# Rescheduling of the Vector, Pool and Tensor engine work inside each supertile of the fast attention path: mask extraction, adjacency checks and loads, epilogue steps, and row-group transposes

A Trainium2 kernel in raw Bass, reviewed for correctness before it was run.

## The reference

~~~python
import numpy as np
import jax
import jax.numpy as jnp
def _softmax(x, axis=-1):
    return jax.nn.softmax(x, axis=axis)
def _gelu(x):
    return jax.nn.gelu(x, approximate=True)
def _silu(x):
    return jax.nn.silu(x)
def _sigmoid(x):
    return jax.nn.sigmoid(x)
def _layernorm(x, axis=-1, eps=1e-05):
    m = jnp.mean(x, axis=axis, keepdims=True)
    v = jnp.var(x, axis=axis, keepdims=True)
    return (x - m) / jnp.sqrt(v + eps)
def _scatter_add(tgt, idx, src, axis=0):
    return tgt.at[idx].add(src)
def _segment_sum(src, seg, n):
    return jax.ops.segment_sum(src, seg, n)
kernel_name = 'mk_adj_resnorm_d2_adj_r2_2f5a1f'
def setup_inputs(seed: int=0):
    np.random.seed(seed)
    _w = jnp.asarray
    def _rec_inputs():
        import jax
        import jax.numpy as jnp
        _gk = jax.random.key(seed)
        x = -9.806e-05 + 1 * jax.random.normal(jax.random.fold_in(_gk, 1), (4096, 64), jnp.float32)
        _a = jax.random.bernoulli(jax.random.fold_in(_gk, 2), 0.000488281, (4096, 4096))
        _a = jnp.logical_or(_a, jnp.swapaxes(_a, -1, -2))
        _a = jnp.logical_or(_a, jnp.eye(4096, dtype=bool))
        adj = _a.astype(jnp.int32)
        return (x, adj)
    x, adj = _rec_inputs()
    def _L0_gnn_setup():
        import jax, jax.numpy as jnp
        import numpy as np
        N = 4096
        D = 64
        NEG_INF = -9000000000000000.0
        LEAKY_SLOPE = 0.01
        key = jax.random.key(seed)
        k1, k2, k3 = jax.random.split(key, 3)
        h = jax.random.normal(k1, (N, D), dtype=jnp.float32)
        adj = jax.random.randint(k2, (N, N), 0, 2, dtype=jnp.int32)
        bound = float(np.sqrt(6.0 / (2 * D + 1)))
        a = jax.random.uniform(k3, (2 * D, 1), dtype=jnp.float32, minval=-bound, maxval=bound)
        return {'h': h, 'adj': adj, 'a': a}
    _L0_gnn_all = _L0_gnn_setup()
    _L0_gnn_in = {k: v for k, v in _L0_gnn_all.items() if k in ('a',)}
    del _L0_gnn_all
    def _L1_gnn_setup():
        import jax, jax.numpy as jnp
        import numpy as np
        ALPHA = 0.2
        NEG_INF = -9000000000000000.0
        key = jax.random.key(seed)
        k1, k2, k3, k4 = jax.random.split(key, 4)
        N, F_IN, F_OUT = (512, 64, 64)
        h = jax.random.normal(k1, (N, F_IN), dtype=jnp.float32)
        adj = jax.random.randint(k2, (N, N), 0, 2, dtype=jnp.int32)
        lim_W = 1.414 * np.sqrt(6.0 / (F_IN + F_OUT))
        W = jax.random.uniform(k3, (F_IN, F_OUT), minval=-lim_W, maxval=lim_W, dtype=jnp.float32)
        lim_a = 1.414 * np.sqrt(6.0 / (2 * F_OUT + 1))
        a = jax.random.uniform(k4, (2 * F_OUT, 1), minval=-lim_a, maxval=lim_a, dtype=jnp.float32)
        return {'h': h, 'adj': adj, 'W': W, 'a': a}
    _L1_gnn_all = _L1_gnn_setup()
    _L1_gnn_in = {k: v for k, v in _L1_gnn_all.items() if k in ('W', 'a')}
    del _L1_gnn_all
    return {'x': x, 'adj': adj, 'L0_gnn_a': _L0_gnn_in['a'], 'L1_gnn_W': _L1_gnn_in['W'], 'L1_gnn_a': _L1_gnn_in['a']}
def reference(x, adj, L0_gnn_a, L1_gnn_W, L1_gnn_a):
    import jax
    import jax.numpy as jnp
    def _L0_gnn_ref(h, adj, a):
        import jax, jax.numpy as jnp
        import numpy as np
        N = 4096
        D = 64
        NEG_INF = -9000000000000000.0
        LEAKY_SLOPE = 0.01
        a1 = a[:D, 0]
        a2 = a[D:, 0]
        src = h @ a1
        dst = h @ a2
        e = src[:, None] + dst[None, :]
        e = jnp.where(e > 0, e, LEAKY_SLOPE * e)
        e = jnp.where(adj > 0, e, NEG_INF)
        attention = jax.nn.softmax(e, axis=1)
        h_prime = attention @ h
        return h_prime
    def _L1_gnn_ref(h, adj, W, a):
        import jax, jax.numpy as jnp
        import numpy as np
        ALPHA = 0.2
        NEG_INF = -9000000000000000.0
        F_OUT = W.shape[1]
        Wh = h @ W
        a1, a2 = (a[:F_OUT, 0], a[F_OUT:, 0])
        e = (Wh @ a1)[:, None] + (Wh @ a2)[None, :]
        e = jax.nn.leaky_relu(e, negative_slope=ALPHA)
        scores = jnp.where(adj > 0, e, jnp.float32(NEG_INF))
        attention = jax.nn.softmax(scores, axis=1)
        h_prime = attention @ Wh
        return jax.nn.elu(h_prime)
    x = _layernorm(x + _L0_gnn_ref(x, adj, L0_gnn_a), axis=-1)
    x = _layernorm(x + _L1_gnn_ref(x, adj, L1_gnn_W, L1_gnn_a), axis=-1)
    return x
_drawn_inputs = setup_inputs
def setup_inputs(seed=0):
    import zlib
    import numpy as np
    out = dict(_drawn_inputs(seed))
    spreads = {}
    factors = {}
    for name, (base, spread) in spreads.items():
        noise = np.random.default_rng([zlib.crc32(name.encode()), seed]).standard_normal(out[name].shape)
        drawn = base * np.exp(spread * noise) if base else spread * noise
        out[name] = jnp.asarray(drawn.astype(out[name].dtype))
    for name, factor in factors.items():
        out[name] = (out[name] * factor).astype(out[name].dtype)
    return out
~~~

## The kernel before

This version passed the check below.

Parts that the change does not touch are left out, as marked.

~~~python
from contextlib import ExitStack
import concourse.bass as bass
from concourse import mybir
P = 128
N = 4096
F = 64
NQ = 8
TI = 4
KB = 8
NB = 4
ROWS = TI * P
KP = 2
NU = KB // KP
UW = KP * P
LEAD = 2
FD = F + 1
SPLIT = 3
WC = SPLIT * FD
SR = 4
MR = 2
SLOPE = (0.01, 0.2)
EPS = 1e-5
BELOW, ABOVE = -40.0, 20.0
LEAST = 1e-30
EDGE = 0x38383838
NOT_BINARY = 0xC7C7C7C7
EPI = (13, 17)
EARLY = 6
WEIGH = 4
ALU = mybir.AluOpType
ACT = mybir.ActivationFunctionType
AX = mybir.AxisListType
F32 = mybir.dt.float32
BF16 = mybir.dt.bfloat16
FP8 = mybir.dt.float8e4
I32 = mybir.dt.int32
U32 = mybir.dt.uint32
U16 = mybir.dt.uint16
U8 = mybir.dt.uint8
I8 = mybir.dt.int8
def fast_attention(nc, x, adj, a0, w1, a1, x1_dram, out, flag):
    with ExitStack() as ctx:
        def sb(name, shape, dt):
            return ctx.enter_context(nc.sbuf_tensor(name, shape, dt))
        def ps(name, shape, dt):
            return ctx.enter_context(nc.psum_tensor(name, shape, dt))
        def sem(name):
            return ctx.enter_context(nc.semaphore(name))
        mask_t = sb("mask_t", [P, NQ, KB, TI, P], U32)
        enc = sb("enc", [P, NU, TI, UW], F32)
        odd = sb("odd", [P, TI, UW], U32)
        neg = sb("neg", [P, SR, ROWS, NB], I8)
        pos = sb("pos", [P, MR, ROWS, NB], I8)
        wmov = sb("wmov", [P, KB * NB, 2 * WC], BF16)
        val = sb("val", [P, KB * NB, FD], F32)
        prod = sb("prod", [P, 2, NB, FD], F32)
        xt = sb("xt", [F, ROWS], F32)
        scr = sb("scr", [P, 2, 2 * TI * FD], F32)
        resid = sb("resid", [P, TI, F], F32)
        xout = sb("xout", [P, TI, F], F32)
        ident = sb("ident", [P, P], F32)
        ones = sb("ones", [P, P], F32)
        att0 = sb("att0", [P, 2, F], F32)
        att1 = sb("att1", [F, 2], F32)
        wl1 = sb("wl1", [F, 2 * F], F32)
        proj = sb("proj", [F, F + 2], F32)
        dcol = sb("dcol", [P, 2, KB * NB], F32)
        scol = sb("scol", [P, 2, NQ, TI], F32)
        scur = sb("scur", [P, TI], F32)
        dcen = sb("dcen", [P, KB * NB], F32)
        scen = sb("scen", [P, 2, NQ * TI], F32)
        bcol = sb("bcol", [P, 2, KB * NB], F32)
        acol = sb("acol", [P, 2, 2, NQ, TI], F32)
        stat = sb("stat", [P, 2], F32)
        gst = sb("gst", [2, 4], F32)
        lim = sb("lim", [P, 2, 2], F32)
        strange = sb("strange", [P, 1], F32)
        ok = sb("ok", [P, 2], F32)
        cmax = sb("cmax", [P, 2, 2], F32)
        meanv = sb("meanv", [P, F], F32)
        small = sb("small", [P, 6, TI], F32)
        bst = sb("bst", [P, TI, 6], F32)
        mv = sb("mv", [P, TI, 2], F32)
        def spare(q, half):
# ... lines 85 to 171 left out
        def later(count):
            return not isinstance(count, int) or count > 0
        def apart(eng, count):
            if not isinstance(count, int):
                eng.nop(nofuse=True)
        def is_first(q):
            return isinstance(q, int) and q == 0
        def is_last(q):
            return isinstance(q, int) and q == NQ - 1
        def all_supertiles(eng, body):
            for layer in range(2):
# ... lines 183 to 186 left out
                body(layer, NQ - 1)
        def ahead(layer, q, k, steps):
            if layer == 1 or is_last(q) and k + steps >= KB:
                return None
            return q + (k + steps) // KB, (k + steps) % KB
        def before(layer, q):
            if is_first(q):
                return None if layer == 0 else (0, NQ - 1, NQ - 1)
            return layer, q - 1, NQ * layer + q - 1
        def multiply(eng, ops, layer, g):
            n = NQ * layer + g
            cs = slice(NB * g, NB * g + NB)
            if layer == 1:
                eng.wait_ge(grp_set, 3 * (g + 1))
                eng.wait_ge(b_set, 4 if g < EARLY else 2 * (g - EARLY) + 6)
                eng.wait_ge(mm_done, KB * (NQ - 1) + g + 1)
            for side in range(2):
# ... lines 204 to 252 left out
        def epilogue_norm(eng, ops, layer, q, Q):
# ... lines 254 to 258 left out
            eng.wait_ge(done, end - 3)
            if ops is nc.gpsimd:
                ops.tensor_tensor(rstd, var, mhalf, ALU.pow).then_inc(done, 1)
            ops.tensor_tensor(numf, numf, wide(mv[:, :, 0], F), ALU.subtract).then_inc(done, 1)
# ... lines 263 to 275 left out
        def _(sp):
# ... lines 277 to 280 left out
            sp.dma_start(wl1[:, 0:F], w1).then_inc(w_landed, 16)
            def store(layer, q):
                sp.wait_ge(pdone[layer], EPI[layer] * (q + 1))
                sp.dma_start((x1_v if layer == 0 else out_v)[q], xout[:, :, :]).then_inc(stored, 16)
            def load_resid(layer, q):
                if layer == 1 and is_first(q):
                    sp.wait_ge(pdone[0], EPI[0] * NQ - 4)
                elif later(q):
                    sp.wait_ge(pdone[layer], EPI[layer] * q - 4)
                if layer == 1:
                    sp.wait_ge(stored, 16 * NQ)
                sp.dma_start(resid[:, :, :], (x_v if layer == 0 else x1_v)[q]).then_inc(res_landed, 16)
            def body(layer, q):
                if layer == 0:
                    load_resid(0, q)
                if before(layer, q) is not None:
                    store(*before(layer, q)[0:2])
                if layer == 1:
                    load_resid(1, q)
            all_supertiles(sp, body)
            store(1, NQ - 1)
            sp.wait_ge(stored, 16 * 2 * NQ)
        @block.gpsimd
        def _(pool):
            nc.gpsimd.memset(ident[:, :], 0.0).then_inc(ident_zero, 1)
            nc.gpsimd.memset(odd[:, :, :], 0).then_inc(odd_zero, 1)
            nc.gpsimd.memset(ones[:, :], 1.0).then_inc(ones_set, 1)
            nc.gpsimd.memset(mhalf, -0.5).then_inc(ones_set, 1)
            pool.wait_ge(ident_zero, 1)
            nc.gpsimd.affine_select(out=ident[:, :], in_=ident[:, :], compare_op=ALU.not_equal, fill=1.0,
                                    base=0, pattern=[[-1, P]], channel_multiplier=1).then_inc(ident_set, 1)
            nc.gpsimd.memset(val[:, :, F:FD], 1.0).then_inc(ones_col, 1)
            pool.wait_ge(ones_set, 2)
            def load_adj(q, u):
                if later(q):
                    pool.wait_ge(turned, KB * (q - 1) + KP * (u + 1))
                    pool.wait_ge(looked, NU * (q - 1) + u + 1)
                nc.gpsimd.dma_start(enc8[:, u, :, :], adj_v[q, u]).then_inc(adj_landed[u], 16)
            pool.wait_ge(val_landed, 16)
            for u in range(NU):
                load_adj(0, u)
            pool.wait_ge(val_set, 1)
            pool.wait_ge(ones_col, 1)
            pool.wait_ge(b_set, 2)
            multiply(pool, nc.gpsimd, 0, 0)
            pool.wait_ge(x_landed, 16)
            pool.wait_ge(a_landed, 16)
            nc.gpsimd.tensor_tensor(s_prod[:, TI:], x_all[:, TI:], att0[:, 0, :].unsqueeze(1)
                                    .broadcast_to([P, (NQ - 1) * TI, F]), ALU.mult).then_inc(s_mult, 1)
            for g in range(1, KB):
                multiply(pool, nc.gpsimd, 0, g)
            def body(layer, q):
                done = before(layer, q)
                stages = {0: epilogue_sums, 1: epilogue_empty_rows, 2: epilogue_divide, 4: epilogue_norm,
                          5: epilogue_end}
                loads = {0: (0,), 1: (1,), 3: (2,), 5: (3,)} if layer == 0 and not is_last(q) else {}
                groups = {}
                if layer == 0 and is_last(q):
                    groups = {6: (2, 3, 4)}
                if layer == 1 and is_first(q):
                    groups = {}
                for k in range(KB):
                    for u in loads.get(k, ()):
                        load_adj(q + 1, u)
                    for g in groups.get(k, ()):
                        multiply(pool, nc.gpsimd, 1, g)
                    if done is not None and k in stages:
                        stages[k](pool, nc.gpsimd, *done)
            for layer in range(2):
                for q in range(NQ):
                    body(layer, q)
            pool.wait_ge(pdone[1], EPI[1] * NQ - 3)
            nc.gpsimd.tensor_tensor(rstd, var, mhalf, ALU.pow).then_inc(pdone[1], 1)
        @block.scalar
        def _(act):
            act.dma_start(x_chunks.rearrange("p (k b) d -> p k (b d)", b=NB),
                          x.rearrange("(k p b) d -> p k (b d)", p=P, b=NB)).then_inc(val_landed, 16)
            act.dma_start(x_all[:, 0:TI], x_rows[:, 0:TI]).then_inc(x_first, 16)
            act.wait_ge(val_landed, 16)
            nc.scalar.copy(val[:, :, 0:F], x_chunks).then_inc(val_set, 1)
            act.dma_start(x_all[:, TI:], x_rows[:, TI:]).then_inc(x_landed, 16)
            act.wait_ge(wt_turned, 1)
            nc.scalar.copy(wl1[:, F:2 * F], pg[0:F, 0:F]).then_inc(wt_copied, 1)
            def exps_of_d(layer, c0, c1, n):
                act.wait_ge(dcen_set, n + 1)
                nc.scalar.activation(bcol[:, 0, c0:c1], dcen[:, c0:c1], ACT.Exp).then_inc(b_set, 1)
                nc.scalar.activation(bcol[:, 1, c0:c1], dcen[:, c0:c1], ACT.Exp, scale=SLOPE[layer])\
                    .then_inc(b_set, 1)
            def exps_of_s(layer):
                act.wait_ge(scen_set, 2 * (layer + 1))
                for side, scale in ((0, 1 - SLOPE[layer]), (1, SLOPE[layer] - 1)):
                    nc.scalar.activation(acol[:, layer, side, :, :].rearrange("p q t -> p (q t)"),
                                         scen[:, side, :], ACT.Exp, scale=scale).then_inc(a_set, 1)
            def round_parts(layer, g):
                w = wmov[:, NB * g:NB * g + NB]
                for lot in range(2):
                    for side in range(2):
                        c = side * WC + lot * FD
                        if lot == 0:
                            act.wait_ge(w_prod, 2 * (NQ * layer + g) + side + 1)
                        else:
                            act.wait_ge(w_vec, WEIGH * (NQ * layer + g) + side + 1)
                        nc.scalar.copy(w[:, :, c:c + FD], prod[:, side, :, :]).then_inc(w_act, 1)
            def elu(q):
                act.wait_ge(pdone[1], EPI[1] * q + 9)
                nc.scalar.activation(tmp[:, :, 0:F], tmp[:, :, 0:F], ACT.Exp).then_inc(elu_exp, 1)
            def body(layer, q):
                Q = NQ * layer + q
                done = before(layer, q)
                for k in range(KB):
                    u = KB * Q + k
# ... lines 392 to 401 left out
                    if layer == 0 and is_first(q):
                        if k > 0:
                            round_parts(0, k)
                        if k == 3:
                            exps_of_s(0)
                    if layer == 0 and is_last(q):
                        if k == 2:
                            exps_of_d(1, 0, NB * EARLY, 1)
                        if k >= 4:
                            round_parts(1, k - 4)
                    if layer == 1 and is_first(q):
# ... lines 413 to 418 left out
                        if k == 7:
                            round_parts(1, 7)
                    if done is not None and done[0] == 1 and k == 5:
                        elu(done[1])
                if layer == 1 and is_first(q):
# ... lines 424 to 429 left out
        def _(dve):
            def look(q, u):
                dve.wait_ge(adj_landed[u], 16 * (q + 1))
                if is_first(q) and u == 0:
                    dve.wait_ge(odd_zero, 1)
                else:
                    dve.wait_ge(looked, NU * q + u)
                nc.vector.scalar_tensor_tensor(odd[:, :, :], enc_words[:, u, :, :], NOT_BINARY, odd[:, :, :],
                                               ALU.bitwise_and, ALU.bitwise_or).then_inc(looked, 1)
            def extract(q, k):
                dve.wait_ge(turned, KB * q + k + 1)
                apart(dve, q)
# ... lines 442 to 495 left out
            def sum_parts(layer, q, Q):
# ... lines 497 to 500 left out
                for t in range(TI):
                    if t < TI - 1:
                        dve.wait_ge(acc_ready, (TI - 1) * Q + t + 1)
                    else:
                        dve.wait_ge(mm_done, KB * (Q + 1))
                    nc.vector.tensor_reduce(
                        part[:, t, :, :],
                        acc[t][:, 0:2 * WC].rearrange("p (s r c) -> p s c r", s=2, r=SPLIT),
                        AX.X, ALU.add).then_inc(acc_free, 1)
            def take_reciprocal(layer, q):
                dve.wait_ge(pdone[layer], EPI[layer] * q + 5)
                nc.vector.reciprocal(rden, den).then_inc(recips, 1)
            def take_stats(layer, q, Q):
                dve.wait_ge(pdone[layer], EPI[layer] * (q + 1) - 4)
                for t in range(TI):
# ... lines 516 to 518 left out
                for t in range(TI):
                    nc.vector.bn_aggr(mv[:, t, :], bst[:, t, :]).then_inc(bn_done, 1)
            def copy_turned(g):
                dve.wait_ge(rows_turned, g + 1)
                if later(g):
                    dve.wait_ge(projected, g)
                apart(dve, g)
                nc.vector.tensor_copy(xt[:, :], pg[0:F, :]).then_inc(xt_set, 1)
            def group_values(g):
                dve.wait_ge(projected, g + 1)
                v = pg[:, 0:NB * FD].rearrange("p (b c) -> p b c", c=FD)
                vv = val[:, :, :].rearrange("p (g b) c -> p g b c", b=NB)
                dd = dcol[:, 1, :].rearrange("p (g b) -> p g b", b=NB)
                nc.vector.tensor_copy(vv[:, g, :, 0:F], v[:, :, 0:F]).then_inc(grp_set, 1)
                nc.vector.tensor_copy(dd[:, g, :], v[:, :, F]).then_inc(grp_set, 1)
                nc.vector.tensor_copy(scol[:, 1, g, :], pg[:, NB * FD:NB * FD + TI]).then_inc(grp_set, 1)
            def sum_values():
                nc.vector.tensor_reduce(meanv[:, :], val[:, :, 0:F].rearrange("p c f -> p f c"), AX.X, ALU.add)\
                    .then_inc(mean_sum, 1)
            def find_limits(layer):
                dve.wait_ge(dcen_set, 4 if layer else 1)
                for i, op in enumerate((ALU.min, ALU.max)):
                    nc.vector.tensor_reduce(lim[:, i, layer:layer + 1], dcen[:, :], AX.X, op).then_inc(limits, 1)
            def judge():
                dve.wait_ge(looked, NU * NQ)
                nc.vector.tensor_reduce(strange[:, :], odd[:, :, :], AX.XY, ALU.max).then_inc(limits, 1)
                dve.wait_ge(limits, 5)
                nc.vector.tensor_scalar(lim[:, 0, :], lim[:, 0, :], BELOW, None, ALU.is_ge).then_inc(limits, 1)
                nc.vector.tensor_scalar(lim[:, 1, :], lim[:, 1, :], ABOVE, None, ALU.is_lt).then_inc(limits, 1)
                nc.vector.tensor_scalar(strange[:, :], strange[:, :], 0.0, None, ALU.is_le).then_inc(limits, 1)
                dve.wait_ge(limits, 8)
                nc.vector.tensor_reduce(ok[:, 0:1], lim[:, :, :].rearrange("p a b -> p (a b)"), AX.X, ALU.min)\
                    .then_inc(ok_set, 1)
                dve.wait_ge(ok_set, 1)
                nc.vector.tensor_tensor(ok[:, 0:1], ok[:, 0:1], strange[:, :], ALU.min).then_inc(ok_set, 1)
            def set_flag():
                dve.wait_ge(ok_turned, 1)
                nc.vector.tensor_reduce(ok[0:1, 1:2], pg[0:1, P:2 * P], AX.X, ALU.min).then_inc(ok_set, 1)
                dve.wait_ge(ok_set, 3)
                nc.vector.tensor_scalar(flag[0:1, 0:1], ok[0:1, 1:2], 0.5, None, ALU.is_lt).then_inc(flag_set, 1)
            def take_mean(layer):
                dve.wait_ge(mean_ps, layer + 1)
                nc.vector.tensor_scalar(meanv[:, :], pg[:, 0:F], 1.0 / N, None, ALU.mult).then_inc(mean_set, 1)
            dve.wait_ge(a_landed, 16)
            dve.wait_ge(val_landed, 16)
            nc.vector.tensor_tensor(d_prod, x_chunks, over_rows(att0[:, 1, :], NQ * TI), ALU.mult)\
                .then_inc(d_mult, 1)
            dve.wait_ge(d_mult, 1)
            nc.vector.tensor_reduce(dcol[:, 0, :], d_prod, AX.X, ALU.add).then_inc(d_set, 1)
            dve.wait_ge(w_landed, 16 * 3)
            nc.vector.tensor_copy(proj[:, 0:F], wl1[:, 0:F]).then_inc(proj_set, 1)
            dve.wait_ge(wa_ready, 1)
            nc.vector.tensor_copy(proj[:, F:F + 1], pg[0:F, F + 1:F + 2]).then_inc(proj_set, 1)
            nc.vector.tensor_copy(proj[:, F + 1:F + 2], pg[0:F, F:F + 1]).then_inc(proj_set, 1)
            dve.wait_ge(d_set, 1)
            find_max(0, KB * NB)
            dve.wait_ge(x_first, 16)
            nc.vector.tensor_tensor(s_prod[:, 0:TI], x_all[:, 0:TI], over_rows(att0[:, 0, :], TI), ALU.mult)\
                .then_inc(s_first, 1)
            spread_max(0)
            dve.wait_ge(s_first, 1)
            nc.vector.tensor_reduce(scol[:, 0, 0, :], s_prod[:, 0:TI], AX.X, ALU.add).then_inc(s_set, 1)
            take_max(0)
            dve.wait_ge(s_set, 1)
            set_scur(0, 0, 0)
            centre(0, 0, KB * NB)
            weigh(0, 0)
            extract(0, 0)
            extract(0, 1)
            def body(layer, q):
                Q = NQ * layer + q
                done = before(layer, q)
                for k in range(KB):
                    if done is not None and done[0] == 0 and k == (KB - 1 if layer == 0 else 5):
                        copy_turned(done[1])
                    if done is not None:
                        if k == 3:
                            take_reciprocal(*done[0:2])
                        if k == 7 and done[0] == 1:
                            take_stats(*done)
                    if layer == 0 and is_first(q) and k > 0:
                        weigh(0, k)
                    negative(layer, q, k)
                    positive(layer, q, k)
                    if layer == 0 and k % KP == 0:
                        look(q, k // KP)
                    if done is not None and k == 0:
                        sum_parts(*done)
                    if done is not None and done[0] == 0 and k == (4 if layer == 0 else 3):
                        take_stats(*done)
                    if layer == 1 and is_first(q) and k == 6:
                        group_values(NQ - 1)
                        dve.wait_ge(grp_set, 3 * NQ)
                        centre(1, NB * (EARLY + 1), NB * KB)
                        clip_s(1)
                        multiply(dve, nc.vector, 1, 7)
                        sum_values()
                        find_limits(1)
                        judge()
                        weigh(1, 7)
                    if ahead(layer, q, k, LEAD):
                        extract(*ahead(layer, q, k, LEAD))
                    if done is not None:
                        if layer == 0 and k == 7:
                            group_values(done[1])
                    if layer == 0 and is_first(q) and k == 2:
                        dve.wait_ge(s_mult, 1)
                        nc.vector.tensor_reduce(scol[:, 0, 1:, :].rearrange("p q t -> p (q t)"), s_prod[:, TI:],
                                                AX.X, ALU.add).then_inc(s_set, 1)
                        dve.wait_ge(s_set, 2)
                        clip_s(0)
                    if k == 2:
                        if not is_last(q):
                            set_scur(Q + 1, layer, q + 1)
                        elif layer == 0:
                            set_scur(NQ, 1, 0)
                    if layer == 0 and is_first(q):
                        if k == 5:
                            dve.wait_ge(val_set, 1)
                            sum_values()
                            find_limits(0)
                        if k == 7:
                            take_mean(0)
                    if layer == 0 and is_last(q):
                        if k == 0:
                            dve.wait_ge(grp_set, 3 * (NQ - 2))
                            find_max(1, NB * EARLY)
                        if k == 1:
                            spread_max(1)
                            take_max(1)
                            centre(1, 0, NB * EARLY)
                        if k in (3, 4):
                            multiply(dve, nc.vector, 1, k - 3)
                        if k >= 3:
                            weigh(1, k - 3)
                    if layer == 1 and is_first(q):
                        if k == 0:
                            dve.wait_ge(grp_set, 3 * (NQ - 1))
                            centre(1, NB * EARLY, NB * (EARLY + 1))
                            multiply(dve, nc.vector, 1, 5)
                            weigh(1, 5)
                        if k == 1:
                            multiply(dve, nc.vector, 1, 6)
                            weigh(1, 6)
                        if k == 7:
                            set_flag()
                            take_mean(1)
            all_supertiles(dve, body)
            last = (1, NQ - 1, 2 * NQ - 1)
            sum_parts(*last)
            epilogue_sums(dve, nc.vector, *last)
            epilogue_empty_rows(dve, nc.vector, *last)
            take_reciprocal(*last[0:2])
            epilogue_divide(dve, nc.vector, *last)
            take_stats(*last)
            epilogue_norm(dve, nc.vector, *last)
            epilogue_end(dve, nc.vector, *last)
        @block.tensor
        def _(pe):
            pe.wait_ge(ident_set, 1)
            pe.wait_ge(w_landed, 16 * 3)
            nc.tensor.transpose(pg[0:F, 0:F], wl1[:, 0:F], ident[0:F, 0:F]).then_inc(wt_turned, 1)
            pe.wait_ge(wt_copied, 1)
            nc.tensor.matmul(pg[0:F, F:F + 2], wl1[:, F:2 * F], att1[:, :], start=True, stop=True)\
                .then_inc(wa_ready, 1)
            def turn_masks(q, k):
                n = KB * q + k
                pe.wait_ge(adj_landed[k // KP], 16 * (q + 1))
                if later(n):
                    pe.wait_ge(masked, n)
                for t in range(TI):
                    ins = nc.tensor.transpose(tb[:, t, :], enc[:, k // KP, t, k % KP * P:(k % KP + 1) * P], ident[:, :])
                ins.then_inc(turned, 1)
            def spread_rows(Q, bank):
                pe.wait_ge(scur_set, Q + 1)
                if later(Q - 1):
                    pe.wait_ge(signs, KB * (Q - 1))
                for t in range(TI):
                    ins = nc.tensor.transpose(srcb[:, bank, t * P:(t + 1) * P], scur[:, t:t + 1].broadcast_to([P, P]),
                                              ident[:, :])
                ins.then_inc(spread, 1)
            def turn_stat(layer):
                pe.wait_ge(stat_set, layer + 1)
                nc.tensor.transpose(pg[0:1, 0:P], stat[:, 0:1], ident[:, :]).then_inc(stat_turned, 1)
            def spread_stat(layer):
                pe.wait_ge(gst_set, layer + 1)
                nc.tensor.matmul(pg[:, P:P + 1], ones[0:1, :], gst[0:1, 0:1], start=True, stop=True)\
                    .then_inc(max_spread, 1)
            def turn_group(g):
                pe.wait_ge(pdone[0], EPI[0] * (g + 1))
                pe.wait_ge(mean_set, 1)
                if later(g):
                    pe.wait_ge(grp_set, 3 * g)
                if is_last(g):
                    pe.wait_ge(cmax_set, 2)
                apart(pe, g)
                for t in range(TI):
                    ins = nc.tensor.transpose(pg[0:F, t * P:(t + 1) * P], xout[:, t, :], ident[:, :])
                ins.then_inc(rows_turned, 1)
            def project_group(g):
                pe.wait_ge(xt_set, g + 1)
                pe.wait_ge(proj_set, 3)
                for b in range(NB):
                    nc.tensor.matmul(pg[:, b * FD:(b + 1) * FD], xt[:, b:ROWS:NB], proj[:, 0:FD],
                                     start=True, stop=True)
                for t in range(TI):
                    c = NB * FD + t
                    ins = nc.tensor.matmul(pg[:, c:c + 1], xt[:, t * P:(t + 1) * P], proj[:, FD:FD + 1],
                                           start=True, stop=True)
                ins.then_inc(projected, 1)
            def products(layer, q, k):
                Q = NQ * layer + q
                u = KB * Q + k
                pe.wait_ge(poss, u + 1)
                apart(pe, q)
                if is_first(q):
                    pe.wait_ge(w_vec, WEIGH * (NQ * layer + k + 1))
                for t in range(TI):
                    if k == 0 and later(Q):
                        pe.wait_ge(acc_free, TI * (Q - 1) + t + 1)
                        apart(pe, q)
                    for b in range(NB):
                        c = NB * k + b
                        for side, m in enumerate((pos8[:, k % MR], neg8[:, k % SR])):
                            first = k == 0 and b == 0 and side == 0
                            last = k == KB - 1 and b == NB - 1 and side == 1
                            ins = nc.tensor.matmul(
                                acc[t][:, side * WC:(side + 1) * WC], m[:, t * P:(t + 1) * P, b],
                                wmov[:, c, side * WC:(side + 1) * WC], start=first, stop=last, skip_group_check=True)
                    if k == KB - 1 and t < TI - 1:
                        ins.then_inc(acc_ready, 1)
                ins.then_inc(mm_done, 1)
            def spread_mean(layer):
                pe.wait_ge(mean_sum, layer + 1)
                if layer == 0:
                    pe.wait_ge(cmax_set, 1)
                else:
                    pe.wait_ge(grp_set, 3 * NQ)
                nc.tensor.matmul(pg[:, 0:F], ones[:, :], meanv[:, :], start=True, stop=True).then_inc(mean_ps, 1)
            pe.wait_ge(ones_set, 2)
            pe.wait_ge(proj_set, 3)
            turn_stat(0)
            spread_stat(0)
            spread_rows(0, 0)
            turn_masks(0, 0)
            turn_masks(0, 1)
            def body(layer, q):
                Q = NQ * layer + q
                done = before(layer, q)
                for k in range(KB):
                    if ahead(layer, q, k, LEAD):
                        turn_masks(*ahead(layer, q, k, LEAD))
                    if layer == 0 and done is not None:
                        if k == 6:
                            turn_group(done[1])
                        if k == 7:
                            project_group(done[1])
                    if layer == 0 and is_first(q) and k == 6:
                        spread_mean(0)
                    if layer == 0 and is_last(q) and k == 1:
                        pe.wait_ge(grp_set, 3 * (NQ - 2))
                        turn_stat(1)
                        spread_stat(1)
                    if layer == 1 and is_first(q):
                        if k == 4:
                            turn_group(NQ - 1)
                        if k == 5:
                            project_group(NQ - 1)
                        if k == 7:
                            spread_mean(1)
                            pe.wait_ge(ok_set, 2)
                            nc.tensor.transpose(pg[0:1, P:2 * P], ok[:, 0:1], ident[:, :]).then_inc(ok_turned, 1)
                    if k == 3:
                        if not is_last(q):
                            spread_rows(Q + 1, (q + 1) % 2)
                        elif layer == 0:
                            spread_rows(NQ, 0)
                    products(layer, q, k)
            all_supertiles(pe, body)
def general_attention(nc, x, adj, a0, w1, a1, out):
    R = N // P
    G = R // TI
    NV = 10
    ROW_STEPS = (4, 8)
    with ExitStack() as ctx:
        def sb(name, shape, dt):
            return ctx.enter_context(nc.sbuf_tensor(name, shape, dt))
        def sem(name):
            return ctx.enter_context(nc.semaphore(name))
        xg = sb("g_x", [P, 2, R, F], F32)
        hg = sb("g_h", [P, R, F], F32)
        att = sb("g_att", [P, 2, 2, F], F32)
        wg = sb("g_w", [F, F], F32)
        ident = sb("g_ident", [P, P], F32)
        mhalf = sb("g_mhalf", [P, 1], F32)
        prod = sb("g_prod", [P, R, F], F32)
        s_col = sb("g_s", [P, R, 1], F32)
        d_col = sb("g_d", [P, R], F32)
        d_row = sb("g_d_row", [P, N], F32)
        adj_t = sb("g_adj", [P, N], I32)
        edge = sb("g_edge", [P, N], F32)
        e = sb("g_e", [P, N], F32)
        slope = sb("g_slope", [P, N], F32)
        pt = sb("g_pt", [P, 2, TI, P], F32)
        xc = sb("g_xc", [P, F], F32)
        xct = sb("g_xct", [F, P], F32)
        s_cur = sb("g_s_cur", [P, 1], F32)
        nmax = sb("g_nmax", [P, 1], F32)
        total = sb("g_total", [P, 1], F32)
        o = sb("g_o", [P, F], F32)
        low = sb("g_low", [P, F], F32)
        bst = sb("g_bst", [P, 6], F32)
        mv = sb("g_mv", [P, 2], F32)
        var = sb("g_var", [P, 1], F32)
        rstd = sb("g_rstd", [P, 1], F32)
        spread_ps = ctx.enter_context(nc.psum_tensor("g_spread_ps", [P, TI, P], F32))
        turn_ps = ctx.enter_context(nc.psum_tensor("g_turn_ps", [P, 2, TI, P], F32))
        sum_ps = ctx.enter_context(nc.psum_tensor("g_sum_ps", [P, F], F32))
        xct_ps = ctx.enter_context(nc.psum_tensor("g_xct_ps", [F, P], F32))
        h_ps = ctx.enter_context(nc.psum_tensor("g_h_ps", [P, F], F32))
        landed = sem("g_landed")
        ident_zero = sem("g_ident_zero")
        constants = sem("g_constants")
        chunk_copied = sem("g_chunk_copied")
        chunk_turned = sem("g_chunk_turned")
        turned_copied = sem("g_turned_copied")
        chunk_projected = sem("g_chunk_projected")
        values_set = sem("g_values_set")
        products_set = sem("g_products_set")
        sd_set = sem("g_sd_set")
        d_spread = sem("g_d_spread")
        d_row_set = sem("g_d_row_set")
        adj_landed = sem("g_adj_landed")
# ... lines 852 to 863 left out
        def values(layer):
            return hg[:, :, :] if layer else xg[:, 0]
        def apart(eng, count):
            if not isinstance(count, int):
                eng.nop(nofuse=True)
        block = ctx.enter_context(nc.Block())
        @block.sync
        def _(sp):
# ... lines 872 to 876 left out
            for layer in range(2):
                def row_tile(r):
                    n = R * layer + r
                    if not isinstance(n, int) or n > 0:
                        sp.wait_ge(tile_done, n)
                    sp.dma_start(adj_t[:, :], adj.rearrange("(t p) j -> t p j", p=P)[r]).then_inc(adj_landed, 16)
# ... lines 883 to 958 left out
        def _(dve):
            dve.wait_ge(landed, 16 * 4)
            for layer in range(2):
# ... lines 962 to 982 left out
                def row_tile(r):
# ... lines 984 to 1021 left out
                    apart(dve, r)
                    if layer == 1 and not (isinstance(r, int) and r == 0):
                        dve.wait_ge(stored, 16 * r)
                        apart(dve, r)
# ... lines 1026 to 1049 left out
                    apart(dve, r)
                    nc.vector.tensor_scalar(o[:, :] if layer else xg[:, 1, r, :], o[:, :], mv[:, 0:1], rstd[:, 0:1],
                                            ALU.subtract, ALU.mult).then_inc(tile_done, 1)
                row_tile(0)
# ... lines 1054 to 1056 left out
def program(nc, x, adj, a0, w1, a1, x1_dram, out):
    with nc.sbuf_tensor("spread_flag", [1, 1], I32) as flag:
# ... lines 1059 to 1062 left out
def kernel(x, adj, L0_gnn_a, L1_gnn_W, L1_gnn_a):
# ... lines 1064 to 1069 left out
    for name, a in (("x", x), ("adj", adj), ("a0", L0_gnn_a), ("w1", L1_gnn_W), ("a1", L1_gnn_a)):
        a = _np.ascontiguousarray(a)
        arrays[f"in_{name}"] = a
        args.append(nc.dram_tensor(f"in_{name}", a.shape, _mybir.dt.from_np(a.dtype), kind="ExternalInput").ap())
    args.append(nc.dram_tensor("x1_rows", (N, F), F32, kind="Internal").ap())
    args.append(nc.dram_tensor("out_0", (N, F), F32, kind="ExternalOutput").ap())
# ... lines 1076 to 1079 left out
~~~

## The change

The change smooths the per-supertile pipeline. The Tensor engine issues the mask transposes and the row-group transpose and projection in the middle of each step's products, so the Vector engine gets their results while matmuls still run. The Vector engine extracts masks one step ahead, takes the layer-0 reciprocal and statistics one step earlier, and copies the turned rows at step 6. The binary checks move to steps 1, 2, 5 and 6 through `LOOK`, and Pool's adjacency reloads shift to match.

~~~diff
--- before.py
+++ after.py
@@ -25,8 +25,9 @@
 EDGE = 0x38383838
 NOT_BINARY = 0xC7C7C7C7
 EPI = (13, 17)
 EARLY = 6
+LOOK = (1, 2, 5, 6)
 WEIGH = 4
 ALU = mybir.AluOpType
 ACT = mybir.ActivationFunctionType
 AX = mybir.AxisListType
@@ -332,9 +333,9 @@
             def body(layer, q):
                 done = before(layer, q)
                 stages = {0: epilogue_sums, 1: epilogue_empty_rows, 2: epilogue_divide, 4: epilogue_norm,
                           5: epilogue_end}
-                loads = {0: (0,), 1: (1,), 3: (2,), 5: (3,)} if layer == 0 and not is_last(q) else {}
+                loads = {1: (0,), 2: (1,), 4: (2,), 5: (3,)} if layer == 0 and not is_last(q) else {}
                 groups = {}
                 if layer == 0 and is_last(q):
                     groups = {6: (2, 3, 4)}
                 if layer == 1 and is_first(q):
@@ -583,30 +584,38 @@
             set_scur(0, 0, 0)
             centre(0, 0, KB * NB)
             weigh(0, 0)
             extract(0, 0)
-            extract(0, 1)
             def body(layer, q):
                 Q = NQ * layer + q
                 done = before(layer, q)
                 for k in range(KB):
-                    if done is not None and done[0] == 0 and k == (KB - 1 if layer == 0 else 5):
+                    if done is not None and done[0] == 0 and layer == 1 and k == 5:
                         copy_turned(done[1])
-                    if done is not None:
+                    if done is not None and done[0] == 1:
                         if k == 3:
                             take_reciprocal(*done[0:2])
-                        if k == 7 and done[0] == 1:
+                        if k == 7:
                             take_stats(*done)
                     if layer == 0 and is_first(q) and k > 0:
                         weigh(0, k)
                     negative(layer, q, k)
                     positive(layer, q, k)
-                    if layer == 0 and k % KP == 0:
-                        look(q, k // KP)
                     if done is not None and k == 0:
                         sum_parts(*done)
-                    if done is not None and done[0] == 0 and k == (4 if layer == 0 else 3):
-                        take_stats(*done)
+                    if ahead(layer, q, k, 1):
+                        extract(*ahead(layer, q, k, 1))
+                    if done is not None and done[0] == 0:
+                        if k == 2:
+                            take_reciprocal(*done[0:2])
+                        if k == 3:
+                            take_stats(*done)
+                        if layer == 0 and k == 6:
+                            copy_turned(done[1])
+                        if layer == 0 and k == 7:
+                            group_values(done[1])
+                    if layer == 0 and k in LOOK:
+                        look(q, LOOK.index(k))
                     if layer == 1 and is_first(q) and k == 6:
                         group_values(NQ - 1)
                         dve.wait_ge(grp_set, 3 * NQ)
                         centre(1, NB * (EARLY + 1), NB * KB)
@@ -615,13 +624,8 @@
                         sum_values()
                         find_limits(1)
                         judge()
                         weigh(1, 7)
-                    if ahead(layer, q, k, LEAD):
-                        extract(*ahead(layer, q, k, LEAD))
-                    if done is not None:
-                        if layer == 0 and k == 7:
-                            group_values(done[1])
                     if layer == 0 and is_first(q) and k == 2:
                         dve.wait_ge(s_mult, 1)
                         nc.vector.tensor_reduce(scol[:, 0, 1:, :].rearrange("p q t -> p (q t)"), s_prod[:, TI:],
                                                 AX.X, ALU.add).then_inc(s_set, 1)
@@ -725,16 +729,18 @@
                     c = NB * FD + t
                     ins = nc.tensor.matmul(pg[:, c:c + 1], xt[:, t * P:(t + 1) * P], proj[:, FD:FD + 1],
                                            start=True, stop=True)
                 ins.then_inc(projected, 1)
-            def products(layer, q, k):
+            def products(layer, q, k, between):
                 Q = NQ * layer + q
                 u = KB * Q + k
                 pe.wait_ge(poss, u + 1)
                 apart(pe, q)
                 if is_first(q):
                     pe.wait_ge(w_vec, WEIGH * (NQ * layer + k + 1))
                 for t in range(TI):
+                    if t == TI // 2:
+                        between()
                     if k == 0 and later(Q):
                         pe.wait_ge(acc_free, TI * (Q - 1) + t + 1)
                         apart(pe, q)
                     for b in range(NB):
@@ -765,15 +771,16 @@
             def body(layer, q):
                 Q = NQ * layer + q
                 done = before(layer, q)
                 for k in range(KB):
-                    if ahead(layer, q, k, LEAD):
-                        turn_masks(*ahead(layer, q, k, LEAD))
-                    if layer == 0 and done is not None:
-                        if k == 6:
-                            turn_group(done[1])
-                        if k == 7:
-                            project_group(done[1])
+                    def between():
+                        if ahead(layer, q, k, LEAD):
+                            turn_masks(*ahead(layer, q, k, LEAD))
+                        if layer == 0 and done is not None:
+                            if k == 5:
+                                turn_group(done[1])
+                            if k == 6:
+                                project_group(done[1])
                     if layer == 0 and is_first(q) and k == 6:
                         spread_mean(0)
                     if layer == 0 and is_last(q) and k == 1:
                         pe.wait_ge(grp_set, 3 * (NQ - 2))
@@ -792,9 +799,9 @@
                         if not is_last(q):
                             spread_rows(Q + 1, (q + 1) % 2)
                         elif layer == 0:
                             spread_rows(NQ, 0)
-                    products(layer, q, k)
+                    products(layer, q, k, between)
             all_supertiles(pe, body)
 def general_attention(nc, x, adj, a0, w1, a1, out):
     R = N // P
     G = R // TI
~~~

## The check

The check is the build for the chip, then a run in the instruction-level simulator with its race detector on. The run must end, and the outputs must be finite and agree with the reference within bounds. The ways it can end:

A. it passes
B. a data race: two accesses to the same memory (SBUF, PSUM or DRAM) that nothing orders, a PSUM bank conflict among them
C. a semaphore race: a wait that different increments can meet, or an increment or clear that is not ordered with a wait and can change what the wait sees
D. deadlock or hang: instructions wait on each other for ever, whether the build finds the cycle, the simulator stops, or the run times out
E. NaN or inf turns up in an output or on the way
F. wrong values: finite, but they differ from the reference by more than the check allows
G. a read of memory that was never written or still holds another tile's data, or an access out of bounds
H. the build refuses the kernel: no space, an operand or instruction that the hardware rules do not allow, or a check of the builder such as low-precision accumulation
I. the chip stops the program with an error

## The review, before the run

**Mask pipeline.** `turn_masks` for index n waits on `masked >= n`. `extract` for the same index waits on `turned >= n+1`.
- In the prologue, PE turns 0 and 1. Turn 1 needs `extract(0, 0)`, which DVE still runs there.
- In body k, DVE runs `extract(k+1)`. Its transpose was issued in PE's body k-1, in `between`.
- PE's `between` at k turns k+2 and needs `extract(k+1)`. DVE issues that after `positive(k)`, and PE's first half of products needs only `poss`.
- At the seam, `extract(q+1, 0)` runs in body q at k=7, before `sum_parts` waits on `mm_done`. No cycle here.

**Closure.** `between` captures `k`, but `products` calls it in the same iteration, so the index is right.

**`enc` reuse.** `load_adj(q+1, u)` waits on both readers: `turned >= KB*q + KP*(u+1)` and `looked >= NU*q + u + 1`. The overwrite is ordered.

**PSUM `pg`.**
- `turn_group` waits for `mean_set` and `grp_set >= 3*g`.
- `project_group` waits for `xt_set`, and `group_values` for `projected`.
- Moving them a step earlier keeps these guards.

**Reciprocal and statistics.**
- `take_reciprocal` at k=2 needs `pdone` at 5, from Pool's stages 0 and 1. Stage 1 sits behind `load_adj(q+1, 0)`, which needs the look at DVE k=1. That comes earlier, so it is safe.
- `take_stats` at k=3 needs the divide. That sits behind `load_adj(q+1, 1)`, which needs the look at DVE k=2. Safe.

**Least trusted: DVE step k=6 in layer 0, q from 1 to 6.** The new order puts `copy_turned(done[1])` before `look(q, LOOK.index(k))`, which at k=6 is `look(q, 3)`. With q=1 and done group 0:

1. DVE blocks in `copy_turned(0)` on `dve.wait_ge(rows_turned, g + 1)`, that is `rows_turned >= 1`. `looked` then stands at 4 from q=0 plus 3 from k=1, 2 and 5, so 7.
2. `rows_turned` is incremented only by `turn_group`, here `turn_group(0)`. PE issues it in the `between` of body (0,1), k=5, and it waits on `pe.wait_ge(pdone[0], EPI[0] * (g + 1))`, that is 13.
3. The thirteenth `pdone[0]` increment should be Pool's `epilogue_end`, stage 5. `epilogue_norm` waits for `end - 3` and then adds two, for pow and subtract, which leaves one for `epilogue_end`.
4. In Pool's body the loads of a step precede its stage. At k=5 `loads` has `5: (3,)`, so Pool first runs `load_adj(2, 3)`, which waits for `turned >= 16` and `looked >= 8`.
5. `turned` reaches 16, because `turn_masks(1, 7)` precedes `turn_group` in the same `between`. `looked` needs the eighth increment, `look(1, 3)`, which DVE has queued behind `copy_turned(0)`.

DVE waits on PE, PE on Pool, and Pool on DVE, and no other increment can satisfy any of the three waits. This is the unsatisfiable set of semaphore waits that the Trainium skill's "Debugging Trainium Hangs" names as a cause of kernel hangs.

In the earlier version `look(q, 3)` also ran at k=6, but `copy_turned` stood at the top of k=7. Pool's load, and after it the epilogue's end, was therefore released first. Supertile q=0 does not expose the cycle because `done` is None there. The first layer-0 supertile with a finished predecessor does.

Nothing before that point looks like a race. `odd` is chained by `looked`, extraction happens later than before rather than earlier, and the buffers keep their guards. Numerics are unchanged.

Chances: A 3%, B 1.5%, C 1%, D 92%, E 0.5%, F 0.5%, G 0.5%, H 0.5%, I 0.5%.

Forecast: D

## The result

The version deadlocked.

~~~text
DeadlockException: Deadlock detected!
simulate(): machine quiescent with 5 timeline(s) still parked — deadlock:
  core 0 I-1015: parked on SemWait { wait: SyncWait { sync_type: semaphore, id: 157, ant_name: Some("mm_done"), wait_mode: sem_ge_reg, wait_value: None, wait_reg: Some("Activation_tmp_1012") }, receive_overhead_ns: 4 }
  core 0 I-1855: parked on SemWait { wait: SyncWait { sync_type: semaphore, id: 129, ant_name: Some("rows_turned"), wait_mode: sem_ge_reg, wait_value: None, wait_reg: Some("DVE_tmp_1617") }, receive_overhead_ns: 11 }
  core 0 I-259: parked on SemWait { wait: SyncWait { sync_type: semaphore, id: 126, ant_name: Some("looked"), wait_mode: sem_ge_imm, wait_value: Some(8), wait_reg: None }, receive_overhead_ns: 8 }
  core 0 I-3620: parked on SemWait { wait: SyncWait { sync_type: semaphore, id: 160, ant_name: Some("pdone0"), wait_mode: sem_ge_reg, wait_value: None, wait_reg: Some("PE_tmp_3617") }, receive_overhead_ns: 12 }
  core 0 I-6727: parked on SemWait { wait: SyncWait { sync_type: semaphore, id: 160, ant_name: Some("pdone0"), wait_mode: sem_ge_reg, wait_value: None, wait_reg: Some("SP_tmp_66") }, receive_overhead_ns: 0 }
  Core 0: PL waits for DVE, DVE waits for PE, PE waits for PL.
  The program has branches, so an instruction said to be still to come may never run.
  Core 0: PL is stuck at I-259 (DMACopy, kernel.py:319): looked (Sem126) is 7 and must be >= 8. DVE I-1700 (TensorScalarPtr, kernel.py:438) adds 1 on each pass of its loop, and DVE is stuck in that loop at I-1855; 11 more instructions would add to it.
  Core 0: DVE is stuck at I-1855 (EventSemaphore, just before kernel.py:527): rows_turned (Sem129) is 0 and must be >= 1. PE I-3628 (Matmult, kernel.py:720) would add 1, but comes 6 instructions after I-3620, where PE is stuck; 3 more instructions would add to it.
  Core 0: PE is stuck at I-3620 (EventSemaphore, just before kernel.py:720): pdone0 (Sem160) is 12 and must be >= 13. PL I-261 (TensorTensor, kernel.py:274) would add 1, but comes 1 instruction after I-259, where PL is stuck; 91 more instructions would add to it.
  Core 0: SP is stuck at I-6727 (FusedRegOps, just before kernel.py:285): pdone0 (Sem160) is 12 and must be >= 13. PL I-261 (TensorTensor, kernel.py:274) would add 1, but comes 1 instruction after I-259, where PL is stuck; 91 more instructions would add to it.
[cut]
~~~

## The repair

A later version passed the same check. Against the failing version:

~~~diff
--- before.py
+++ after.py
@@ -328,19 +328,19 @@
             pool.wait_ge(a_landed, 16)
             nc.gpsimd.tensor_tensor(s_prod[:, TI:], x_all[:, TI:], att0[:, 0, :].unsqueeze(1)
                                     .broadcast_to([P, (NQ - 1) * TI, F]), ALU.mult).then_inc(s_mult, 1)
             for g in range(1, KB):
                 multiply(pool, nc.gpsimd, 0, g)
             def body(layer, q):
                 done = before(layer, q)
                 stages = {0: epilogue_sums, 1: epilogue_empty_rows, 2: epilogue_divide, 4: epilogue_norm,
                           5: epilogue_end}
-                loads = {1: (0,), 2: (1,), 4: (2,), 5: (3,)} if layer == 0 and not is_last(q) else {}
+                loads = {2: (0,), 3: (1,), 6: (2, 3)} if layer == 0 and not is_last(q) else {}
                 groups = {}
                 if layer == 0 and is_last(q):
                     groups = {6: (2, 3, 4)}
                 if layer == 1 and is_first(q):
                     groups = {}
                 for k in range(KB):
                     for u in loads.get(k, ()):
                         load_adj(q + 1, u)
                     for g in groups.get(k, ()):
~~~

## Why

**Code order, layer 0, supertile q=1 (finished predecessor: group 0).**

- Pool, step k=5: `load_adj(q + 1, u)` with u=3 comes first, from `5: (3,)`. Then comes `stages[k](pool, nc.gpsimd, *done)`, which is `epilogue_end`.
- PE, step k=5, inside `between`: `turn_masks` for index 7, then `turn_group(0)`.
- DVE, step k=6: `positive`, `extract` of index 7, `copy_turned(0)`, then `look(q, LOOK.index(k))`, which is `look(1, 3)`.

**The waits.**

1. `load_adj(2, 3)` waits for `turned >= KB*1 + KP*4`, which is 16, and `looked >= NU*1 + 3 + 1`, which is 8. `turn_masks(1, 7)` supplies the sixteenth `turned`. `looked` has 4 from q=0 and 3 from k=1, 2 and 5, so 7. Pool's `looked` wait is the immediate 8, which fits this load.
2. The eighth increment is `look(1, 3)`. It stands behind `copy_turned(0)`, which waits on `dve.wait_ge(rows_turned, g + 1)`, that is 1.
3. That increment comes from `turn_group(0)`. It waits on `pe.wait_ge(pdone[0], EPI[0] * (g + 1))`, that is 13.
4. The thirteenth `pdone[0]` stands behind the blocked load on Pool. The tool places it one instruction after I-259.

The tool names the same triangle: "PL waits for DVE, DVE waits for PE, PE waits for PL", with `looked` 7 of 8, `rows_turned` 0 of 1 and `pdone0` 12 of 13.

SP is a follower. Its `store(0, 0)` waits for the same 13. Activation waits on `mm_done`, which a `products` call increments only at its end; PE is parked in the middle of one.

**What brought it in.** The kernel before also loaded unit 3 on Pool at k=5 and looked at it on DVE at k=6. Its `copy_turned` stood at the top of k=7, after that look. The change moved `copy_turned` to k=6 and placed it ahead of the look. q=0 has `done` None, so q=1 is the first trip with all three waits.

**The repair.** The only line changed is `loads = {2: (0,), 3: (1,), 6: (2, 3)}`.

- Unit 3 now follows `epilogue_end` in Pool's order. Pool adds the thirteenth `pdone[0]` without needing the eighth `looked`. PE turns the group, DVE copies it and looks, and Pool's load at k=6 is released. This removes an edge of the cycle, so it is a cure. `load_adj` keeps both its waits, so `enc` stays protected.
- The moves of units 0, 1 and 2 are not needed for this cycle. The failing run reached `looked` 7 and `pdone0` 12, so those loads had already passed for this supertile. The looks they need, at k=1, 2 and 5, all precede `copy_turned`. Their moves put the loads later relative to the epilogue stages. What they gain is not shown.

Two smaller changes should do: `5: (3,)` turned into `6: (3,)` with the other entries kept, or `look` moved ahead of `copy_turned` in DVE's step 6. Both are not run. For the second, the run shows that DVE reaches this place with PE parked, since it is stuck in `copy_turned` itself.

**Not settled.** The body of `epilogue_end` and Activation's waiting line are left out. The count of 13 rests on `EPI` and on the tool's 12. The run shown stops in this first cycle. It says nothing about whether the failing version held another fault further on; the repaired version passes the whole check.

## On a chip

It would hang a chip too: the three waits follow from the order within each engine's instruction stream, so no timing can release them. This rests on the code and on the Trainium skill's "Debugging Trainium Hangs", which lists an unsatisfiable set of semaphore waits as a cause of hangs; no chip run is shown.

## The review in hindsight

The review was right, and its five steps match the tool's three waits, their thresholds of 8, 1 and 13, and the 7 at which `looked` stands. The deciding step was the fourth: "In Pool's body the loads of a step precede its stage." That put the thirteenth `pdone[0]` behind a load that needs the eighth `looked`. The fifth step then found that increment queued on DVE behind `copy_turned(0)`.

It also explained why the kernel before was free of the cycle with the same Pool load at k=5: `copy_turned` came after the look.

One statement was too broad, with no effect on the forecast. "PE's first half of products needs only `poss`" leaves out `pe.wait_ge(acc_free, TI * (Q - 1) + t + 1)` at k=0 and the `w_vec` wait in the first supertile of a layer. At k=0 the first half needs `sum_parts` on DVE. DVE runs it before `extract(q, 1)`, which the transpose in `between` waits for, so that place holds no cycle.

## What to carry to other kernels

When steps are reordered on several engines at once, write out each engine's new order and mark, for every wait, which instruction supplies the last increment and what stands ahead of it on its own engine. A load that waits for a buffer to be free also delays everything queued after it on the issuing engine, here the last increment of an epilogue. Two operations swapped within one step can close a cycle even when every single wait keeps its old count. Do the count on the first trip that has a finished predecessor, since the opening trip may skip the waits.
